# A change to a kernel

A Trainium2 kernel in raw Bass. Each change is traced through the code before it is run; then its result is given, and at the end why.

## The inputs

From the reference program:

~~~python
kernel_name = 'mk_prb_d1_jaxref_r8_3a9162'
~~~

The reference program's inputs, by name, type and shape:

~~~text
L0_attn_x: float32 [8, 512, 128]
L0_attn_norm_w: float32 [128]
L0_attn_in_proj_w: float32 [512, 128]
L0_attn_conv_w: float32 [256, 1, 4]
L0_attn_conv_b: float32 [256]
L0_attn_x_proj_w: float32 [40, 256]
L0_attn_dt_proj_w: float32 [256, 8]
L0_attn_dt_proj_b: float32 [256]
L0_attn_A_log: float32 [256, 16]
L0_attn_D_param: float32 [256]
L0_attn_out_proj_w: float32 [128, 256]
L0_ffn_w_router: float32 [8, 128]
L0_ffn_w_gate: float32 [8, 128, 352]
L0_ffn_w_up: float32 [8, 128, 352]
L0_ffn_w_down: float32 [8, 352, 128]
~~~

## The kernel

This version passes the check below. Parts that the changes do not touch are left out, as marked.

~~~python
import numpy as np
import concourse.bass as bass
from concourse import mybir
from contextlib import ExitStack
FP32 = mybir.dt.float32
BF16 = mybir.dt.bfloat16
ALU = mybir.AluOpType
ACT = mybir.ActivationFunctionType
AX = mybir.AxisListType
def build(nc, x, norm_w, w_in, conv_w, conv_b, x_proj, x_proj_r, dt_proj, dt_b, a_log, d_par, w_out,
          w_router, w_gate, w_up, w_down, ident, rank8, before, steps, pick, x_slots, y_slots, out):
    P = 128
    NB, T, H = 8, 512, 128
    TT = T // P
    NT = NB * TT
    NH = 2
    C = NH * P
    S = 16
    K = conv_w.shape[0]
    R = dt_proj.shape[0]
    E, F = w_gate.shape[0], w_gate.shape[2]
    FC = [(f, min(128, F - f)) for f in range(0, F, 128)]
    NJ = 72
    assert NJ * P >= 2 * NT * P + E * (P - 1) and x_slots.shape[0] == (NJ + 1) * P
    MB = NJ // (NB - 2)
    KB = 96
    NXS = 4
    ND = 4
    NG = 8
    LN_EPS = 1e-5
    RMS_EPS = float(np.finfo(np.float32).eps)
    ST_LN, ST_RMS, ST_NORM, ST_TOP, ST_SEL, ST_SLOT, ST_TILE = 7, 15, 20, 33, 34, 55, 58
    ctx = ExitStack()
    with ctx:
        def sb(name, shape, dt=FP32):
            return ctx.enter_context(nc.sbuf_tensor(name, shape, dt))
        def sem(name):
            return ctx.enter_context(nc.semaphore(name))
        id_sb = sb("id_sb", [P, P])
# ... lines 40 to 50 left out
        d_sb = sb("d_sb", [P, NH])
        wo_sb = sb("wo_sb", [P, NH, H])
        wr_sb = sb("wr_sb", [P, E])
        wg_sb = sb("wg_sb", [P, E, F])
        wu_sb = sb("wu_sb", [P, E, F])
        wd_sb = sb("wd_sb", [P, E, 3, H])
        x_sb = sb("x_sb", [P, NT, H])
        tmp = [sb(f"tmp{i}", [P, NT]) for i in range(4)]
        mean = sb("mean", [P, NT])
# ... lines 60 to 73 left out
        base = sb("base", [P, E])
        slot = sb("slot", [P, 2, NT], mybir.dt.int32)
        tsum = sb("tsum", [1, NJ])
        texp = sb("texp", [1, NJ], mybir.dt.int32)
        acc = x_sb
        xs = [sb(f"xs{i}", [P, H]) for i in range(NXS)]
        xT = [sb(f"xT{i}", [P, P]) for i in range(2)]
        th = sb("th", [P, F])
        ga = sb("ga", [P, F])
        hid = sb("hid", [P, F])
        hidT = sb("hidT", [P, len(FC), P])
        ys = [sb(f"ys{i}", [P, H]) for i in range(2)]
        u_sb = [sb(f"u_sb{i}", [P, NH, T]) for i in range(2)]
        zs_sb = sb("zs_sb", [P, NH, T])
# ... lines 88 to 123 left out
        bank = [ctx.enter_context(nc.psum_tensor(f"bank{i}", [P, 512], FP32)) for i in range(8)]
        DBU = bank[0:2]
        HT = [bank[2 + q][:, :].rearrange("p (a c) -> p a c", a=2) for q in range(2)]
        YB = bank[2:4]
        FB = bank[4:6]
        GB, UB = bank[6], bank[7]
        XB = bank[1]
        XO = len(FC) * P
        TB = (bank[0:2], bank[6:8])
        names = """in_small in_taps in_x0 in_x1 in_x2 in_x3 in_moe fill w_scaled ones rk_mm scat xs_in0 xs_in1
                   xs_in2 xs_in3 xt_mm xt_rdy th_rdy ga_rdy hid_rdy hq_mm hq_rdy dn_mm ys_rdy ys_out0 ys_out1 gat0
                   gat1 gat2 gat3 gat4 gat5 gat6 gat7 comb dbuT_a sp_corr a_ready stats_bn st rms_rt xn_w xh_w
                   xn_pe xnT_a xh_pe xhT_c lgmm exp_rt x_pad acc_w g_mm u_mm bct_rdy bb_mm bb_cp dbu_p pick_rdy
                   pick_dve br_mm br_hi br_rem br_mid br_rdy dbu_rdy da_rdy h_rdy ht_rdy y_acc xc_mm u_rdy v_mm
                   v_out bc_mm bc_rdy z_mm z_rdy sp_exp sp_ln sp_rem sp_w z_th wdt_mm wdt_rdy delta_rdy du_rdy
                   dut_mm dut_rdy yb_mm g_sum g_rdy o_mm o_rdy o_out""".split()
        s = {k: sem(k) for k in names}
        BEGIN = {"o_mm": 1, "hid_rdy": 1, "hq_rdy": 1, "dn_mm": 1, "u_mm": 1, "ga_rdy": 1, "hq_mm": 1, "ys_rdy": 1,
                 "ys_out0": 16, "ys_out1": 16, "xh_pe": 2, "xn_pe": 2, "xnT_a": 2, "xhT_c": 2, "lgmm": 2 * TT, "bb_cp": 2, "dbu_p": 4}
        def begin(eng, *mine):
            for name in mine:
                eng.sem_inc(s[name], BEGIN[name])
        def wait(eng, name, val):
            val = val + BEGIN.get(name, 0)
            if isinstance(val, int) and val <= 0:
                return
            eng.wait_ge(s[name], val)
        MOE = [k for k in range(S) if k % 4 != 3]
        assert len(MOE) == MB and MB % NXS == 0
        def tile_of(b, k):
            return (b - 1) * MB + sum(m < k for m in MOE)
        def par_of(k):
            return sum(m < k for m in MOE) % 2
        def half_of(b, k):
            return (b - 1) * (MB // 2) + sum(m < k for m in MOE) // 2
        MSTEPS = (NB - 2) * S
        Z_STEP = {8: 1, 11: 0}
# ... lines 161 to 163 left out
        SMALL = 16 * 16
        NX, XT = 4, NT // 4
        zblk = g_sb[:, 0, 0:P]
        @block.sync
        def _(sp):
            begin(sp, "ys_out0", "ys_out1")
            for i in range(NX):
                sp.dma_start(x_sb[:, i * XT:(i + 1) * XT, :], x_v[:, i * XT:(i + 1) * XT, :]).then_inc(s[f"in_x{i}"], 16)
            sp.wait_ge(s["ones"], 3)
            sp.wait_ge(s["in_small"], SMALL)
            sp.wait_ge(s[f"in_x{NX - 1}"], 16)
            sp.dma_start(x_slots.rearrange("(p a) h -> p (a h)", p=P).rearrange("p (r c) -> p r c", c=P),
                         zblk[:, :].unsqueeze(1).to_broadcast([P, NJ + 1, P])).then_inc(s["fill"], 16)
            sp.dma_start(wg_sb[:, :, :], w_gate.rearrange("e h f -> h e f")).then_inc(s["in_moe"], 16)
            sp.dma_start(wu_sb[:, :, :], w_up.rearrange("e h f -> h e f")).then_inc(s["in_moe"], 16)
            for c, (f0, fn) in enumerate(FC):
                sp.dma_start(wd_sb[0:fn, :, c, :], w_down[:, f0:f0 + fn, :].rearrange("e f h -> f e h")).then_inc(s["in_moe"], 16)
            def load(j, i):
                wait(sp, "xt_mm", j - NXS + 1)
                sp.dma_start(xs[i][:, :], x_slots[bass.ds(j * P, P), :]).then_inc(s[f"xs_in{i}"], 16)
            def store(j, q):
                wait(sp, "ys_rdy", j + 1)
                sp.dma_start(y_slots[bass.ds(j * P, P), :], ys[q][:, :]).then_inc(s[f"ys_out{q}"], 16)
            sp.wait_ge(s["scat"], 16 * 2 * NT)
            for i in range(NXS):
                load(i, i)
            with sp.Fori(1, NJ // NXS) as n:
                for i in range(NXS):
                    load(NXS * n + i, i)
                    store(NXS * (n - 1) + i, i % 2)
            load(NJ, 0)
            for i in range(NXS):
                store(NJ - NXS + i, i % 2)
            for b in range(NB):
                if b < NB - 1:
                    sp.wait_ge(s["comb"], 2 * TT * (b + 1))
                else:
                    sp.wait_ge(s["o_rdy"], NB)
                sp.dma_start(out_v[:, b * TT:(b + 1) * TT, :], acc[:, b * TT:(b + 1) * TT, :]).then_inc(s["o_out"], 16)
            sp.wait_ge(s["o_out"], 16 * NB)
        def remainder(eng, ops, b, halves=(0, 1)):
            eng.wait_ge(s["sp_corr"], b + 1)
            for hf in halves:
                ops.tensor_tensor(sp_m[:, hf, :], sp_m[:, hf, :], sp_y[:, hf, :], ALU.subtract).then_inc(s["sp_rem"], 1)
# ... lines 208 to 219 left out
        def gate(eng, ops, b, halves=(0, 1)):
            for hf in halves:
                eng.wait_ge(s["g_sum"], 2 * b + hf + 1)
                if hf == 0:
                    eng.wait_ge(s["z_rdy"], 2 * b + 2)
                ops.tensor_tensor(g_sb[:, hf, :], g_sb[:, hf, :], zs_sb[:, hf, :], ALU.mult).then_inc(s["g_rdy"], 1)
        @block.scalar
        def _(act):
            begin(act, "hq_rdy", "ys_rdy", "xnT_a", "xhT_c", "bb_cp")
            for dst, src in ((id_sb[:, :], ident), (rank_sb[:, :], rank8), (nw_sb[:, :], norm_w), (win_sb[:, :], w_in),
                             (cb_sb[:, :], conv_b), (dtb_sb[:, :], dt_b), (d_sb[:, :], d_par), (dtw_sb[:, :], dt_proj),
                             (wr_sb[:, :], w_router), (xp_sb[:, :, :], x_proj), (xr_sb[:, :], x_proj_r), (wo_sb[:, :, :], w_out),
                             (a_sb[:, :, :], a_log), (before_sb[:, :], before), (steps_sb[:, :], steps), (pick_sb[:, :], pick)):
                act.dma_start(dst, src).then_inc(s["in_small"], 16)
            act.wait_ge(s["in_small"], SMALL)
            nc.scalar.activation(a_sb[:, :, :], a_sb[:, :, :], ACT.Exp).then_inc(s["a_ready"], 1)
# ... lines 236 to 248 left out
            def xh_out(b, q):
                wait(act, "xh_pe", b + 1)
                nc.scalar.activation(xhT[:, bass.ds(b, 1), K - 1:], TB[q][1][:, :], ACT.Copy).then_inc(s["xhT_c"], 1)
# ... lines 252 to 272 left out
            def scaled(b, k):
                q = b % 2
                if b == 0:
                    wait(act, "dbu_rdy", 2 * (k - 1))
                    if k == 0:
                        act.wait_ge(s["dut_rdy"], 2)
                elif k < 4:
                    act.wait_ge(s["h_rdy"], 2 * (b * S + k - 1))
                    act.wait_ge(s["dut_rdy"], 4)
                else:
                    act.wait_ge(s["dbu_rdy"], 2 * (S + k - 3))
                for t in range(TT):
                    last = nc.scalar.activation(dbuT[k % 2][:, t, :], duT[:, t, :], ACT.Copy,
                                                scale=bc_sb[q][:, t, k:k + 1])
                last.then_inc(s["dbuT_a"], 1)
# ... lines 288 to 292 left out
            def b_copy(b, k):
                m = (b - 1) * S + k
                act.wait_ge(s["bb_mm"], m + 1)
                wait(act, "dbu_p", 2 * (m - 1))
                nc.scalar.activation(b_all[:, k % 2, :], DBU[0][:, :], ACT.Copy).then_inc(s["bb_cp"], 1)
            BEHIND = (3, 4, 5, 6, 7, 11, 12, 13, 15)
            def step(b, q, k, more, moe, edge):
                ahead = (b, q, k + 2) if k + 2 < S else (b + 1, 1 - q, k + 2 - S) if more else None
                here, prev = moe and k in MOE, moe and k - 1 in MOE
                behind = k in BEHIND
                if not edge and not behind:
                    b_copy(ahead[0], ahead[2])
                if here:
                    slots_out(b, k)
                if ahead and not behind:
                    decay(*ahead)
                if edge and k == 0 and not more:
                    wait(act, "dbu_p", 2 * (MSTEPS + 2))
                    input_turned(1)
                if edge and k + 1 < S and (more or k > 0):
                    scaled(b, k + 1)
                if here:
                    gate_out(b, k)
                if prev:
                    hidden_out(b, k)
                if not edge and behind:
                    b_copy(ahead[0], ahead[2])
                if ahead and behind:
                    decay(*ahead)
                if k in Z_STEP:
                    z_gate(b, k)
                if prev:
                    out_out(b, k)
                if more:
                    front(b + 1, 1 - q, k)
# ... lines 328 to 333 left out
            def slots_out(b, k):
                j, q = tile_of(b, k) + 1, 1 - par_of(k)
                act.wait_ge(s["xt_mm"], j + 1)
                nc.scalar.activation(xT[q][:, :], XB[:, XO:XO + P], ACT.Copy).then_inc(s["xt_rdy"], 1)
            def gate_out(b, k):
                j = tile_of(b, k)
                act.wait_ge(s["g_mm"], j + 1)
                wait(act, "ga_rdy", j)
                nc.scalar.activation(th[:, :], GB[:, 0:F], ACT.Tanh, scale=0.5).then_inc(s["th_rdy"], 1)
            def hidden_out(b, k):
                j = tile_of(b, k)
                wait(act, "hq_mm", j)
                wait(act, "dn_mm", j - 1)
                nc.scalar.activation(hidT[:, :, :].rearrange("p c t -> p (c t)"), XB[:, 0:len(FC) * P],
                                     ACT.Copy).then_inc(s["hq_rdy"], 1)
            def out_out(b, k):
                j, q = tile_of(b, k), par_of(k - 1)
                wait(act, "dn_mm", j)
                wait(act, f"ys_out{q}", 16 * half_of(b, k - 1))
                nc.scalar.activation(ys[q][:, :], XB[:, 0:H], ACT.Copy).then_inc(s["ys_rdy"], 1)
            def front(b, q, k):
                if k == 3:
                    wait(act, "g_sum", 2 * (b - 1))
                    wait(act, "du_rdy", 2 * (b - 1))
                    for hf in range(NH):
                        act.wait_ge(s["xc_mm"], 2 * b + hf + 1)
                        nc.scalar.activation(u_sb[q][:, hf, :], FB[hf][:, :], ACT.Silu,
                                             bias=cb_sb[:, hf:hf + 1]).then_inc(s["u_rdy"], 1)
                if k in (5, 6):
                    hf = k - 5
                    if hf == 0:
                        wait(act, "delta_rdy", 2 * b)
                    act.wait_ge(s["v_mm"], 2 * b + hf + 1)
                    nc.scalar.activation(sp_m[:, hf, :], FB[hf][:, :], ACT.Relu, bias=dtb_sb[:, hf:hf + 1])
                    nc.scalar.activation(sp_y[:, hf, :], FB[hf][:, :], ACT.Abs,
                                         bias=dtb_sb[:, hf:hf + 1]).then_inc(s["v_out"], 1)
                    act.wait_ge(s["v_out"], 2 * b + hf + 1)
                    nc.scalar.activation(sp_y[:, hf, :], sp_y[:, hf, :], ACT.Exp, scale=-1.0).then_inc(s["sp_exp"], 1)
                if k == 7:
                    act.wait_ge(s["br_mm"], b + 1)
                    nc.scalar.activation(bct, FB[0][0:2 * S, :], ACT.Copy).then_inc(s["bct_rdy"], 1)
                    if not isinstance(b, int) or b > 0:
                        nc.scalar.activation(b_row[q][:, :], FB[0][0:KB, :], ACT.Copy).then_inc(s["br_hi"], 1)
                if k == 11:
                    act.wait_ge(s["sp_w"], b + 1)
                    nc.scalar.activation(sp_l[:, :, :], sp_d[:, :, :], ACT.Ln).then_inc(s["sp_ln"], 1)
                if k == 9:
                    act.wait_ge(s["bc_mm"], b + 1)
                    nc.scalar.activation(bc_sb[q][:, :, :], FB[0][:, :].rearrange("p (t c) -> p t c", t=TT)[:, :, 0:2 * S],
                                         ACT.Copy).then_inc(s["bc_rdy"], 1)
                    if not isinstance(b, int) or b > 0:
                        act.wait_ge(s["br_rem"], b)
                        nc.scalar.activation(b_row[q][32:64, :], b_rem[32:64, :], ACT.Copy)
                        nc.scalar.activation(b_mid[64:96, :], b_rem[64:96, :], ACT.Copy).then_inc(s["br_mid"], 1)
# ... lines 388 to 416 left out
        def _(pool):
            begin(pool, "dbu_p")
            with nc.allow_non_contiguous_dma(reason="taps over all partitions"):
                pool.dma_start(cw_sb[:, :, :].rearrange("p k c -> p (k c)"),
                               conv_w.rearrange("(a k) c -> a (k c)", a=1).to_broadcast([P, K * C])).then_inc(s["in_taps"], 16)
            nc.gpsimd.memset(xhT[:, :, 0:K - 1], 0.0).then_inc(s["x_pad"], 1)
            nc.gpsimd.memset(xb_sb[:, :, :], 0.0).then_inc(s["pick_rdy"], 1)
            nc.gpsimd.memset(bct_full[:, 2 * P + NT * 6:], 0.0).then_inc(s["x_pad"], 1)
            nc.gpsimd.memset(ones_sb[:, :], 1.0).then_inc(s["ones"], 1)
            nc.gpsimd.memset(zero_sb[:, :], 0.0).then_inc(s["ones"], 1)
            nc.gpsimd.memset(zblk, 0.0).then_inc(s["ones"], 1)
            pool.wait_ge(s["in_small"], SMALL)
            pool.wait_ge(s["in_taps"], 16)
            pool.wait_ge(s["a_ready"], 1)
            nc.gpsimd.tensor_scalar(a_sb[:, :, :], a_sb[:, :, :], -1.0, 1.0, ALU.mult, ALU.mult).then_inc(s["w_scaled"], 1)
            nc.gpsimd.tensor_scalar(wz_sb[:, :], win_sb[:, C:2 * C], nw_sb[:, 0:1], 1.0, ALU.mult, ALU.mult).then_inc(s["w_scaled"], 1)
            nc.gpsimd.tensor_scalar(wo_sb[:, :, :], wo_sb[:, :, :], 0.5, 1.0, ALU.mult, ALU.mult).then_inc(s["w_scaled"], 1)
            nc.gpsimd.tensor_scalar(wk_sb[:, 0, :], win_sb[:, 0:C], nw_sb[:, 0:1], 1.0, ALU.mult, ALU.mult).then_inc(s["w_scaled"], 1)
            pool.wait_ge(s["w_scaled"], 4)
            for k in range(K - 1, -1, -1):
                nc.gpsimd.tensor_tensor(wk_sb[:, k, :], wk_sb[:, 0, :], cw_sb[:, k, :], ALU.mult).then_inc(s["w_scaled"], 1)
# ... lines 438 to 445 left out
            def scaled(b, q, k):
                m, n = (b - 1) * S + k, b * S + k
                if k == 0:
                    pool.wait_ge(s["du_rdy"], 2 * b + 2)
                wait(pool, "bb_cp", m + 1)
                pool.wait_ge(s["h_rdy"], 2 * (n - 1))
                for hf in range(NH):
                    nc.gpsimd.tensor_tensor(dbu[k % 2][:, hf, :], du[q][:, hf, :], b_all[:, k % 2, :],
                                            ALU.mult).then_inc(s["dbu_p"], 1)
            def step(b, q, k, more, back, edge):
                if not edge:
                    if k + 1 < S:
                        scaled(b, q, k + 1)
                    else:
                        scaled(b + 1, 1 - q, 0)
                elif not more and k == 0:
                    scaled(b, q, 1)
                if back and more and k in (2, 3):
                    gate(pool, nc.gpsimd, b - 1, (k - 2,))
                if more:
                    front(b + 1, 1 - q, k)
            def front(b, q, k):
                if k in (9, 10):
                    remainder(pool, nc.gpsimd, b, (k - 9,))
                if k in (12, 13):
                    softplus(pool, nc.gpsimd, b, q, (k - 12,))
                if k in (13, 14):
                    input_scale(pool, nc.gpsimd, b, q, (k - 13,))
# ... lines 474 to 504 left out
        def _(dve):
            begin(dve, "hid_rdy", "ga_rdy")
            cnt = [0]
            def st(ins):
                cnt[0] += 1
                ins.then_inc(s["st"], 1)
                dve.wait_ge(s["st"], cnt[0])
# ... lines 512 to 568 left out
            st(nc.vector.tensor_scalar(p2[:, :], p2[:, :], 0.5, None, ALU.mult))
            dve.wait_ge(s["rk_mm"], 2)
            flat = lambda v: v[:, :, :].rearrange("p n e -> p (n e)")
            st(nc.vector.tensor_copy(flat(rank), bank[2][:, 0:NT * E]))
            st(nc.vector.tensor_copy(flat(tot), bank[2][:, NT * E:2 * NT * E]))
            dve.wait_ge(s["ones"], 2)
            for e in range(E):
                last = nc.vector.tensor_tensor_scan(incl[:, :, e], tot[:, :, e], zero_sb[:, :], 0.0, ALU.add, ALU.add)
            st(last)
# ... lines 578 to 592 left out
            st(nc.vector.tensor_tensor(tkey[:, :, :], ends[0:1, :].unsqueeze(1).to_broadcast([1, NJ, E]),
                                       steps_sb[0:1, NT:].unsqueeze(2).to_broadcast([1, NJ, E]), ALU.is_le))
            st(nc.vector.tensor_reduce(tsum[:, :], tkey[:, :, :], AX.X, ALU.add))
            st(nc.vector.tensor_scalar(texp[:, :], tsum[:, :], float(E - 1), None, ALU.min))
            assert cnt[0] == ST_TILE, cnt
            dve.wait_ge(s["acc_w"], NB)
            def scans(b, k):
# ... lines 600 to 634 left out
            def store(b):
                wait(dve, "o_mm", b + 1)
                a_b = acc[:, bass.ds(b * TT, TT), :]
                nc.vector.tensor_tensor(a_b, GB[:, :].rearrange("p (t c) -> p t c", t=TT), a_b,
                                        ALU.add).then_inc(s["o_rdy"], 1)
            def experts(b, k):
                j = tile_of(b, k)
                dve.wait_ge(s["th_rdy"], j + 1)
                wait(dve, "hid_rdy", j)
                nc.vector.scalar_tensor_tensor(ga[:, :], th[:, :], 1.0, GB[:, 0:F], ALU.add, ALU.mult).then_inc(s["ga_rdy"], 1)
                wait(dve, "ga_rdy", j + 1)
                wait(dve, "u_mm", j + 1)
                wait(dve, "hq_mm", j)
                nc.vector.tensor_tensor(hid[:, :], ga[:, :], UB[:, 0:F], ALU.mult).then_inc(s["hid_rdy"], 1)
            def combine(n):
                if n < NT - TT:
                    dve.wait_ge(s["o_rdy"], n // TT + 1)
                for c, p in enumerate((p1, p2)):
                    for m in (n, n + 1):
                        if c:
                            dve.wait_ge(s["comb"], 2 * n + 1 + m - n)
                        else:
                            dve.wait_ge(s[f"gat{m % NG}"], 32 * (m // NG + 1))
                        nc.vector.scalar_tensor_tensor(acc[:, m, :], yg[m % NG][:, c, :], p[:, m:m + 1], acc[:, m, :],
                                                       ALU.mult, ALU.add).then_inc(s["comb"], 1)
# ... lines 660 to 665 left out
            LATE = (4, 12)
            def step(b, q, k, more, back, moe):
                scans(b, k)
                if moe and k - 1 in LATE:
                    experts(b, k - 1)
                if back and k == 1:
                    skip(b - 1, 1 - q)
                if back and not more and k == 2:
                    gate(dve, nc.vector, b - 1)
                if back and k == (4 if more else 7):
                    store(b - 1)
                if k > 0:
                    sums(b, q, k - 1)
                elif back:
                    sums(b - 1, 1 - q, S - 1)
                if moe and k in MOE and k not in LATE:
                    experts(b, k)
                if more and k == 7:
                    soft(b + 1)
                if k in Z_STEP:
                    z_gate(b, k)
                if more and k in (8, 10):
                    b_rest(b + 1, 1 - q, k)
                if isinstance(b, int) and b == 0:
                    if k == 9:
                        remainder(dve, nc.vector, 1)
                    if k == 12:
                        softplus(dve, nc.vector, 1, 1)
                    if k == 13:
                        input_scale(dve, nc.vector, 1, 1)
                if not more and k > 1:
                    combine(2 * k - 4)
# ... lines 698 to 729 left out
            store(NB - 1)
        @block.tensor
        def _(pe):
            begin(pe, "o_mm", "dn_mm", "u_mm", "hq_mm", "xh_pe", "xn_pe", "lgmm")
            MM = nc.tensor.matmul
            pe.wait_ge(s["in_small"], SMALL)
            def xn_turn(b, q):
                for t in range(TT):
                    pe.wait_ge(s["xn_w"], b * TT + t + 1)
                    if t == 0:
                        wait(pe, "xnT_a", b - 1)
                    last = nc.tensor.transpose(TB[q][0][:, t * P:(t + 1) * P], xn_all[:, b * TT + t, :], id_sb[:, :])
                last.then_inc(s["xn_pe"], 1)
# ... lines 743 to 775 left out
            def b_spread(b, q, k):
                m = (b - 1) * S + k
                if k == 0:
                    pe.wait_ge(s["br_rdy"], b)
                wait(pe, "bb_cp", m)
                MM(DBU[0][:, :], pick_bf[:, k, :], b_row[q][:, :], start=True, stop=True).then_inc(s["bb_mm"], 1)
# ... lines 782 to 792 left out
            def h_turn(b, k, parts=(0, 1)):
                n = b * S + k
                pe.wait_ge(s["h_rdy"], 2 * n + 2)
                if k == 0:
                    wait(pe, "g_sum", 2 * b)
                for i in parts:
                    wait(pe, "y_acc", TT * (n - 1) + 2 * i + 2)
                    for t in (2 * i, 2 * i + 1):
                        for hf in range(NH):
                            last = nc.tensor.transpose(HT[i][:, t % 2, hf * P:(hf + 1) * P], h_sb[k % 2][:, hf, t * P:(t + 1) * P], id_sb[:, :])
                    last.then_inc(s["ht_rdy"], 1)
            TAPS = {0: ((0, 0), (0, 1), (0, 2), (0, 3)), 1: ((1, 0),), 2: ((1, 1), (1, 2), (1, 3))}
            def front(b, q, k):
                for hf, tap in TAPS.get(k, ()):
                    if hf == 0 and tap == 0 and (not isinstance(b, int) or b > 0):
                        if isinstance(b, int):
                            pe.wait_ge(s["dut_rdy"], 2)
                        else:
                            pe.wait_ge(s["z_rdy"], 2 * (b - 1))
                    last = MM(FB[hf][:, :], wk_sb[:, tap, hf * P:(hf + 1) * P], xhT[:, bass.ds(b, 1), tap:tap + T],
                              start=(tap == 0), stop=(tap == K - 1))
                    if tap == K - 1:
                        last.then_inc(s["xc_mm"], 1)
                if k in (4, 5):
                    hf = k - 4
                    if hf == 0:
                        pe.wait_ge(s["u_rdy"], 2 * b + 2)
                        pe.wait_ge(s["wdt_rdy"], 1)
                    for c in range(NH):
                        last = MM(FB[hf][:, :], wdt_sb[:, c, hf * P:(hf + 1) * P], u_sb[q][:, c, :], start=(c == 0), stop=(c == 1))
                    last.then_inc(s["v_mm"], 1)
                if k == 7:
                    pe.wait_ge(s["v_out"], 2 * b + 1)
                    for hf in range(NH):
                        last = MM(FB[0][0:KB, :], xb_sb[:, hf, :], u_sb[q][:, hf, :], start=(hf == 0), stop=(hf == 1))
                    last.then_inc(s["br_mm"], 1)
                if k == 9:
                    pe.wait_ge(s["bct_rdy"], b + 1)
                    if not isinstance(b, int) or b > 0:
                        pe.wait_ge(s["br_rem"], b)
                    for t in range(TT):
                        last = nc.tensor.transpose(FB[0][:, t * P:(t + 1) * P], bct_full[:, t * P:(t + 1) * P], id_sb[:, :])
                    last.then_inc(s["bc_mm"], 1)
# ... lines 836 to 846 left out
            def y_turn(b):
                pe.wait_ge(s["y_acc"], TT * S * (b + 1))
                for hf in range(NH):
                    for t in range(TT):
                        last = nc.tensor.transpose(YB[hf][:, t * P:(t + 1) * P], y_sb[:, t, hf * P:(hf + 1) * P], id_sb[:, :])
                    last.then_inc(s["yb_mm"], 1)
            def project(b):
                pe.wait_ge(s["g_rdy"], 2 * b + 2)
                for t in range(TT):
                    for hf in range(NH):
                        last = MM(GB[:, t * H:(t + 1) * H], g_sb[:, hf, t * P:(t + 1) * P], wo_sb[:, hf, :],
                                  start=(hf == 0), stop=(hf == 1))
                last.then_inc(s["o_mm"], 1)
            def hidden_turn(j):
                wait(pe, "hid_rdy", j)
                for c, (f0, fn) in enumerate(FC):
                    last = nc.tensor.transpose(XB[0:fn, c * P:(c + 1) * P], hid[:, f0:f0 + fn], id_sb[:, :])
                last.then_inc(s["hq_mm"], 1)
            def slots_turn(j, i, rounds):
                pe.wait_ge(s[f"xs_in{i}"], 16 * (rounds + 1))
                nc.tensor.transpose(XB[:, XO:XO + P], xs[i][:, :], id_sb[:, :]).then_inc(s["xt_mm"], 1)
            def expert(j):
                return nc.tensor.value_load(texp[0:1, bass.ds(j, 1)], min_val=0, max_val=E - 1)
            def down(j, e):
                wait(pe, "hq_rdy", j)
                for c, (f0, fn) in enumerate(FC):
                    last = MM(XB[:, 0:H], hidT[0:fn, c, :], wd_sb[0:fn, bass.ds(e, 1), c, :], start=(c == 0),
                              stop=(c == len(FC) - 1))
                last.then_inc(s["dn_mm"], 1)
            def gate(j, q, e):
                pe.wait_ge(s["xt_rdy"], j + 1)
                wait(pe, "ga_rdy", j)
                MM(GB[:, 0:F], xT[q][:, :], wg_sb[:, bass.ds(e, 1), :], start=True, stop=True).then_inc(s["g_mm"], 1)
            def up(j, q, e):
                wait(pe, "hid_rdy", j)
                MM(UB[:, 0:F], xT[q][:, :], wu_sb[:, bass.ds(e, 1), :], start=True, stop=True).then_inc(s["u_mm"], 1)
            def step(b, q, k, more, back, moe, edge, e_prev):
                here, prev = moe and k in MOE, moe and k - 1 in MOE
                j = tile_of(b, k)
                e_here = expert(j) if here else None
                h_at = (b, k - 1) if k > 0 else (b - 1, S - 1) if back else None
                if back and k == 1:
                    h_at = None
                if not edge:
                    b_spread(b if k + 2 < S else b + 1, q if k + 2 < S else 1 - q, (k + 2) % S)
                elif back and k == 0:
                    input_turn(b, q)
                elif k > 1 or not back:
                    dbu_turn(b, k)
                if back and k == 1:
                    y_turn(b - 1)
                if h_at:
                    h_turn(*h_at, (0,))
                if here:
                    wait(pe, "ys_rdy", j - 1 if prev else j)
                    pe.wait_ge(s["xt_rdy"], j + 1)
                    i_next = sum(m < k for m in MOE) + 1
                    slots_turn(j + 1, i_next % NXS, (b - 1) * (MB // NXS) + i_next // NXS)
                if h_at:
                    h_turn(*h_at, (1,))
                if here:
                    if k == 4:
                        pe.wait_ge(s["o_rdy"], b)
                    gate(j, par_of(k), e_here)
                if prev:
                    if here:
                        pe.wait_ge(s["xt_rdy"], j + 2)
                    else:
                        wait(pe, "ys_rdy", j - 1)
                    hidden_turn(j)
                if here:
                    up(j, par_of(k), e_here)
                if back and k == 1:
                    h_turn(b, 0)
                if prev and not here:
                    down(j, e_prev)
                if more and k != 4:
                    front(b + 1, 1 - q, k)
                if k + 1 in Z_STEP:
                    z_mm(b, k, more)
                if back and k == (3 if more else 6):
                    project(b - 1)
                if prev and here:
                    down(j, e_prev)
                if more and k == 4:
                    front(b + 1, 1 - q, k)
                return e_here
            def batch(b, q, more, back, moe, edge):
                e = None
                for k in range(S):
                    e = step(b, q, k, more, back, moe, edge, e)
            pe.wait_ge(s["w_scaled"], 8)
            pe.wait_ge(s["x_pad"], 2)
            pe.wait_ge(s["pick_rdy"], 4)
            wait(pe, "xhT_c", 1)
            for k in range(4):
                front(0, 0, k)
# ... lines 944 to 961 left out
            slots_turn(0, 0, 0)
            b_spread(1, 1, 0)
            b_spread(1, 1, 1)
            pe.wait_ge(s["in_moe"], 16 * (2 + len(FC)))
            with pe.Fori(0, (NB - 2) // 2) as j:
                batch(2 * j + 1, 1, True, True, True, False)
                batch(2 * j + 2, 0, True, True, True, False)
            batch(NB - 1, 1, False, True, False, True)
            h_turn(NB - 1, S - 1)
            y_turn(NB - 1)
            project(NB - 1)
_IN = ["x", "norm_w", "w_in", "conv_w", "conv_b", "x_proj", "x_proj_r", "dt_proj", "dt_b", "a_log", "d_par", "w_out",
       "w_router", "w_gate", "w_up", "w_down", "ident", "rank8", "before", "steps", "pick"]
def kernel(L0_attn_x, L0_attn_norm_w, L0_attn_in_proj_w, L0_attn_conv_w, L0_attn_conv_b, L0_attn_x_proj_w,
           L0_attn_dt_proj_w, L0_attn_dt_proj_b, L0_attn_A_log, L0_attn_D_param, L0_attn_out_proj_w,
           L0_ffn_w_router, L0_ffn_w_gate, L0_ffn_w_up, L0_ffn_w_down):
    import concourse.bacc as bacc
    from concourse.bass_utils import run_bass_kernel_spmd
    def halves(a):
        a = np.asarray(a)
        return a.reshape(2, 128, -1).transpose(1, 0, 2)
    arrays = {
        "x": np.asarray(L0_attn_x).reshape(4096, 128),
        "norm_w": np.asarray(L0_attn_norm_w).reshape(128, 1),
        "w_in": np.asarray(L0_attn_in_proj_w).T,
# ... lines 987 to 993 left out
        "d_par": halves(L0_attn_D_param)[:, :, 0],
        "w_out": halves(np.asarray(L0_attn_out_proj_w).T),
        "w_router": np.asarray(L0_ffn_w_router).T,
        "w_gate": np.asarray(L0_ffn_w_gate),
        "w_up": np.asarray(L0_ffn_w_up),
        "w_down": np.asarray(L0_ffn_w_down),
        "ident": np.eye(128, dtype=np.float32),
        "rank8": np.tile(8.0 - np.arange(8, dtype=np.float32), (128, 1)),
        "before": np.triu(np.ones((128, 128), np.float32), 1),
        "steps": np.tile(np.concatenate([128 * np.arange(32), np.arange(72)]).astype(np.float32), (128, 1)),
    }
    arrays["pick"] = np.tile(np.eye(32, 16, dtype=np.float32), (3, 1))
    nc = bacc.Bacc("TRN2", target_bir_lowering=False, num_devices=1)
    sent, args = {}, []
    for name in _IN:
        a = np.ascontiguousarray(arrays[name])
        sent[f"in_{name}"] = a
        args.append(nc.dram_tensor(f"in_{name}", a.shape, mybir.dt.from_np(a.dtype), kind="ExternalInput").ap())
    out = nc.dram_tensor("out", (4096, 128), FP32, kind="ExternalOutput").ap()
    x_slots = nc.dram_tensor("x_slots", (73 * 128, 128), FP32, kind="Internal").ap()
    y_slots = nc.dram_tensor("y_slots", (72 * 128, 128), FP32, kind="Internal").ap()
    build(nc, *args, x_slots, y_slots, out)
    r = run_bass_kernel_spmd(nc, [sent], core_ids=[0])
    return r.results[0]["out"].reshape(8, 512, 128)
~~~

## The check

Each version is built for the chip and then run in the instruction-level simulator with its race detector on. The run must end, and the outputs must be finite and agree with the reference within bounds. A version can fail by a data race, a semaphore race, a deadlock, NaN or inf, wrong values, a read of memory that it has not written, or a refusal by the build. The simulator fills memory that was never written with NaN and refuses most reads of bytes that still belong to an earlier tile.

## Change 1, to the kernel above

~~~diff
--- before.py
+++ after.py
@@ -8,7 +8,7 @@
 ACT = mybir.ActivationFunctionType
 AX = mybir.AxisListType
 def build(nc, x, norm_w, w_in, conv_w, conv_b, x_proj, x_proj_r, dt_proj, dt_b, a_log, d_par, w_out,
-          w_router, w_gate, w_up, w_down, ident, rank8, before, steps, pick, x_slots, y_slots, out):
+          w_router, w_gu, w_dn, ident, rank8, before, steps, pick, x_slots, y_slots, out):
     P = 128
     NB, T, H = 8, 512, 128
     TT = T // P
@@ -18,13 +18,17 @@
     S = 16
     K = conv_w.shape[0]
     R = dt_proj.shape[0]
-    E, F = w_gate.shape[0], w_gate.shape[2]
-    FC = [(f, min(128, F - f)) for f in range(0, F, 128)]
+    E, F = w_gu.shape[0], w_gu.shape[2] // 2
+    NF = 3
+    FS = F // NF
+    FW = F - (NF - 1) * FS
+    FN = [FS] * (NF - 1) + [FW]
     NJ = 72
-    assert NJ * P >= 2 * NT * P + E * (P - 1) and x_slots.shape[0] == (NJ + 1) * P
+    assert NJ * P >= 2 * NT * P + E * (P - 1) and x_slots.shape[0] == (NJ + 4) * P
     MB = NJ // (NB - 2)
     KB = 96
     NXS = 4
+    NW = 3
     ND = 4
     NG = 8
     LN_EPS = 1e-5
@@ -51,9 +55,8 @@
         d_sb = sb("d_sb", [P, NH])
         wo_sb = sb("wo_sb", [P, NH, H])
         wr_sb = sb("wr_sb", [P, E])
-        wg_sb = sb("wg_sb", [P, E, F])
-        wu_sb = sb("wu_sb", [P, E, F])
-        wd_sb = sb("wd_sb", [P, E, 3, H])
+        wgu_sb = [sb(f"wgu_sb{i}", [P, 2 * F]) for i in range(NW)]
+        wd_sb = [sb(f"wd_sb{i}", [P, NF, H]) for i in range(NW)]
         x_sb = sb("x_sb", [P, NT, H])
         tmp = [sb(f"tmp{i}", [P, NT]) for i in range(4)]
         mean = sb("mean", [P, NT])
@@ -74,14 +77,13 @@
         base = sb("base", [P, E])
         slot = sb("slot", [P, 2, NT], mybir.dt.int32)
         tsum = sb("tsum", [1, NJ])
-        texp = sb("texp", [1, NJ], mybir.dt.int32)
+        texp = sb("texp", [1, NJ + NW], mybir.dt.int32)
         acc = x_sb
         xs = [sb(f"xs{i}", [P, H]) for i in range(NXS)]
         xT = [sb(f"xT{i}", [P, P]) for i in range(2)]
-        th = sb("th", [P, F])
-        ga = sb("ga", [P, F])
-        hid = sb("hid", [P, F])
-        hidT = sb("hidT", [P, len(FC), P])
+        th = sb("th", [FW, NF * P])
+        ga = sb("ga", [FW, NF * P])
+        hid = [sb(f"hid{i}", [FW, NF * P]) for i in range(2)]
         ys = [sb(f"ys{i}", [P, H]) for i in range(2)]
         u_sb = [sb(f"u_sb{i}", [P, NH, T]) for i in range(2)]
         zs_sb = sb("zs_sb", [P, NH, T])
@@ -128,17 +130,17 @@
         FB = bank[4:6]
         GB, UB = bank[6], bank[7]
         XB = bank[1]
-        XO = len(FC) * P
+        XO = NF * P
         TB = (bank[0:2], bank[6:8])
-        names = """in_small in_taps in_x0 in_x1 in_x2 in_x3 in_moe fill w_scaled ones rk_mm scat xs_in0 xs_in1
-                   xs_in2 xs_in3 xt_mm xt_rdy th_rdy ga_rdy hid_rdy hq_mm hq_rdy dn_mm ys_rdy ys_out0 ys_out1 gat0
+        names = """in_small in_taps in_x0 in_x1 in_x2 in_x3 w_in0 w_in1 w_in2 fill w_scaled ones rk_mm scat xs_in0 xs_in1
+                   xs_in2 xs_in3 xt_mm xt_rdy th_rdy ga_rdy hid_rdy dn_mm ys_rdy ys_out0 ys_out1 gat0
                    gat1 gat2 gat3 gat4 gat5 gat6 gat7 comb dbuT_a sp_corr a_ready stats_bn st rms_rt xn_w xh_w
                    xn_pe xnT_a xh_pe xhT_c lgmm exp_rt x_pad acc_w g_mm u_mm bct_rdy bb_mm bb_cp dbu_p pick_rdy
                    pick_dve br_mm br_hi br_rem br_mid br_rdy dbu_rdy da_rdy h_rdy ht_rdy y_acc xc_mm u_rdy v_mm
                    v_out bc_mm bc_rdy z_mm z_rdy sp_exp sp_ln sp_rem sp_w z_th wdt_mm wdt_rdy delta_rdy du_rdy
                    dut_mm dut_rdy yb_mm g_sum g_rdy o_mm o_rdy o_out""".split()
         s = {k: sem(k) for k in names}
-        BEGIN = {"o_mm": 1, "hid_rdy": 1, "hq_rdy": 1, "dn_mm": 1, "u_mm": 1, "ga_rdy": 1, "hq_mm": 1, "ys_rdy": 1,
+        BEGIN = {"o_mm": 1, "hid_rdy": 1, "dn_mm": 2, "u_mm": 1, "ga_rdy": 1, "ys_rdy": 1,
                  "ys_out0": 16, "ys_out1": 16, "xh_pe": 2, "xn_pe": 2, "xnT_a": 2, "xhT_c": 2, "lgmm": 2 * TT, "bb_cp": 2, "dbu_p": 4}
         def begin(eng, *mine):
             for name in mine:
@@ -169,31 +171,34 @@
             begin(sp, "ys_out0", "ys_out1")
             for i in range(NX):
                 sp.dma_start(x_sb[:, i * XT:(i + 1) * XT, :], x_v[:, i * XT:(i + 1) * XT, :]).then_inc(s[f"in_x{i}"], 16)
-            sp.wait_ge(s["ones"], 3)
+            sp.wait_ge(s["ones"], 4)
             sp.wait_ge(s["in_small"], SMALL)
             sp.wait_ge(s[f"in_x{NX - 1}"], 16)
             sp.dma_start(x_slots.rearrange("(p a) h -> p (a h)", p=P).rearrange("p (r c) -> p r c", c=P),
-                         zblk[:, :].unsqueeze(1).to_broadcast([P, NJ + 1, P])).then_inc(s["fill"], 16)
-            sp.dma_start(wg_sb[:, :, :], w_gate.rearrange("e h f -> h e f")).then_inc(s["in_moe"], 16)
-            sp.dma_start(wu_sb[:, :, :], w_up.rearrange("e h f -> h e f")).then_inc(s["in_moe"], 16)
-            for c, (f0, fn) in enumerate(FC):
-                sp.dma_start(wd_sb[0:fn, :, c, :], w_down[:, f0:f0 + fn, :].rearrange("e f h -> f e h")).then_inc(s["in_moe"], 16)
+                         zblk[:, :].unsqueeze(1).to_broadcast([P, NJ + NXS, P])).then_inc(s["fill"], 16)
             def load(j, i):
                 wait(sp, "xt_mm", j - NXS + 1)
                 sp.dma_start(xs[i][:, :], x_slots[bass.ds(j * P, P), :]).then_inc(s[f"xs_in{i}"], 16)
             def store(j, q):
                 wait(sp, "ys_rdy", j + 1)
                 sp.dma_start(y_slots[bass.ds(j * P, P), :], ys[q][:, :]).then_inc(s[f"ys_out{q}"], 16)
+            def weights(j, i):
+                wait(sp, "dn_mm", j - NW + 1)
+                e = sp.value_load(texp[0:1, bass.ds(j, 1)], min_val=0, max_val=E - 1)
+                sp.dma_start(wgu_sb[i][:, :], w_gu[bass.ds(e, 1), :, :].rearrange("a p f -> p (a f)")).then_inc(s[f"w_in{i}"], 16)
+                sp.dma_start(wd_sb[i][:, :, :].rearrange("p c h -> p (c h)"),
+                             w_dn[bass.ds(e, 1), :, :].rearrange("a p f -> p (a f)")).then_inc(s[f"w_in{i}"], 16)
+            sp.wait_ge(s["st"], ST_TILE)
+            for i in range(NW):
+                weights(i, i)
             sp.wait_ge(s["scat"], 16 * 2 * NT)
             for i in range(NXS):
                 load(i, i)
-            with sp.Fori(1, NJ // NXS) as n:
-                for i in range(NXS):
-                    load(NXS * n + i, i)
-                    store(NXS * (n - 1) + i, i % 2)
-            load(NJ, 0)
-            for i in range(NXS):
-                store(NJ - NXS + i, i % 2)
+            with sp.Fori(0, NJ // MB) as n:
+                for i in range(MB):
+                    load(MB * n + i + NXS, i % NXS)
+                    store(MB * n + i, i % 2)
+                    weights(MB * n + i + NW, i % NW)
             for b in range(NB):
                 if b < NB - 1:
                     sp.wait_ge(s["comb"], 2 * TT * (b + 1))
@@ -225,7 +230,7 @@
                 ops.tensor_tensor(g_sb[:, hf, :], g_sb[:, hf, :], zs_sb[:, hf, :], ALU.mult).then_inc(s["g_rdy"], 1)
         @block.scalar
         def _(act):
-            begin(act, "hq_rdy", "ys_rdy", "xnT_a", "xhT_c", "bb_cp")
+            begin(act, "ys_rdy", "xnT_a", "xhT_c", "bb_cp")
             for dst, src in ((id_sb[:, :], ident), (rank_sb[:, :], rank8), (nw_sb[:, :], norm_w), (win_sb[:, :], w_in),
                              (cb_sb[:, :], conv_b), (dtb_sb[:, :], dt_b), (d_sb[:, :], d_par), (dtw_sb[:, :], dt_proj),
                              (wr_sb[:, :], w_router), (xp_sb[:, :, :], x_proj), (xr_sb[:, :], x_proj_r), (wo_sb[:, :, :], w_out),
@@ -313,8 +318,6 @@
                     scaled(b, k + 1)
                 if here:
                     gate_out(b, k)
-                if prev:
-                    hidden_out(b, k)
                 if not edge and behind:
                     b_copy(ahead[0], ahead[2])
                 if ahead and behind:
@@ -339,13 +342,7 @@
                 j = tile_of(b, k)
                 act.wait_ge(s["g_mm"], j + 1)
                 wait(act, "ga_rdy", j)
-                nc.scalar.activation(th[:, :], GB[:, 0:F], ACT.Tanh, scale=0.5).then_inc(s["th_rdy"], 1)
-            def hidden_out(b, k):
-                j = tile_of(b, k)
-                wait(act, "hq_mm", j)
-                wait(act, "dn_mm", j - 1)
-                nc.scalar.activation(hidT[:, :, :].rearrange("p c t -> p (c t)"), XB[:, 0:len(FC) * P],
-                                     ACT.Copy).then_inc(s["hq_rdy"], 1)
+                nc.scalar.activation(th[:, :], GB[0:FW, 0:NF * P], ACT.Tanh, scale=0.5).then_inc(s["th_rdy"], 1)
             def out_out(b, k):
                 j, q = tile_of(b, k), par_of(k - 1)
                 wait(act, "dn_mm", j)
@@ -424,6 +421,7 @@
             nc.gpsimd.memset(bct_full[:, 2 * P + NT * 6:], 0.0).then_inc(s["x_pad"], 1)
             nc.gpsimd.memset(ones_sb[:, :], 1.0).then_inc(s["ones"], 1)
             nc.gpsimd.memset(zero_sb[:, :], 0.0).then_inc(s["ones"], 1)
+            nc.gpsimd.memset(texp[:, NJ:], 0).then_inc(s["ones"], 1)
             nc.gpsimd.memset(zblk, 0.0).then_inc(s["ones"], 1)
             pool.wait_ge(s["in_small"], SMALL)
             pool.wait_ge(s["in_taps"], 16)
@@ -571,7 +569,7 @@
             flat = lambda v: v[:, :, :].rearrange("p n e -> p (n e)")
             st(nc.vector.tensor_copy(flat(rank), bank[2][:, 0:NT * E]))
             st(nc.vector.tensor_copy(flat(tot), bank[2][:, NT * E:2 * NT * E]))
-            dve.wait_ge(s["ones"], 2)
+            dve.wait_ge(s["ones"], 3)
             for e in range(E):
                 last = nc.vector.tensor_tensor_scan(incl[:, :, e], tot[:, :, e], zero_sb[:, :], 0.0, ALU.add, ALU.add)
             st(last)
@@ -593,7 +591,7 @@
             st(nc.vector.tensor_tensor(tkey[:, :, :], ends[0:1, :].unsqueeze(1).to_broadcast([1, NJ, E]),
                                        steps_sb[0:1, NT:].unsqueeze(2).to_broadcast([1, NJ, E]), ALU.is_le))
             st(nc.vector.tensor_reduce(tsum[:, :], tkey[:, :, :], AX.X, ALU.add))
-            st(nc.vector.tensor_scalar(texp[:, :], tsum[:, :], float(E - 1), None, ALU.min))
+            st(nc.vector.tensor_scalar(texp[:, 0:NJ], tsum[:, :], float(E - 1), None, ALU.min))
             assert cnt[0] == ST_TILE, cnt
             dve.wait_ge(s["acc_w"], NB)
             def scans(b, k):
@@ -641,11 +639,11 @@
                 j = tile_of(b, k)
                 dve.wait_ge(s["th_rdy"], j + 1)
                 wait(dve, "hid_rdy", j)
-                nc.vector.scalar_tensor_tensor(ga[:, :], th[:, :], 1.0, GB[:, 0:F], ALU.add, ALU.mult).then_inc(s["ga_rdy"], 1)
+                nc.vector.scalar_tensor_tensor(ga[:, :], th[:, :], 1.0, GB[0:FW, 0:NF * P], ALU.add, ALU.mult).then_inc(s["ga_rdy"], 1)
                 wait(dve, "ga_rdy", j + 1)
                 wait(dve, "u_mm", j + 1)
-                wait(dve, "hq_mm", j)
-                nc.vector.tensor_tensor(hid[:, :], ga[:, :], UB[:, 0:F], ALU.mult).then_inc(s["hid_rdy"], 1)
+                wait(dve, "dn_mm", j - 1)
+                nc.vector.tensor_tensor(hid[par_of(k)][:, :], ga[:, :], UB[0:FW, 0:NF * P], ALU.mult).then_inc(s["hid_rdy"], 1)
             def combine(n):
                 if n < NT - TT:
                     dve.wait_ge(s["o_rdy"], n // TT + 1)
@@ -730,7 +728,7 @@
             store(NB - 1)
         @block.tensor
         def _(pe):
-            begin(pe, "o_mm", "dn_mm", "u_mm", "hq_mm", "xh_pe", "xn_pe", "lgmm")
+            begin(pe, "o_mm", "dn_mm", "u_mm", "xh_pe", "xn_pe", "lgmm")
             MM = nc.tensor.matmul
             pe.wait_ge(s["in_small"], SMALL)
             def xn_turn(b, q):
@@ -857,33 +855,32 @@
                         last = MM(GB[:, t * H:(t + 1) * H], g_sb[:, hf, t * P:(t + 1) * P], wo_sb[:, hf, :],
                                   start=(hf == 0), stop=(hf == 1))
                 last.then_inc(s["o_mm"], 1)
-            def hidden_turn(j):
-                wait(pe, "hid_rdy", j)
-                for c, (f0, fn) in enumerate(FC):
-                    last = nc.tensor.transpose(XB[0:fn, c * P:(c + 1) * P], hid[:, f0:f0 + fn], id_sb[:, :])
-                last.then_inc(s["hq_mm"], 1)
             def slots_turn(j, i, rounds):
                 pe.wait_ge(s[f"xs_in{i}"], 16 * (rounds + 1))
                 nc.tensor.transpose(XB[:, XO:XO + P], xs[i][:, :], id_sb[:, :]).then_inc(s["xt_mm"], 1)
-            def expert(j):
-                return nc.tensor.value_load(texp[0:1, bass.ds(j, 1)], min_val=0, max_val=E - 1)
-            def down(j, e):
-                wait(pe, "hq_rdy", j)
-                for c, (f0, fn) in enumerate(FC):
-                    last = MM(XB[:, 0:H], hidT[0:fn, c, :], wd_sb[0:fn, bass.ds(e, 1), c, :], start=(c == 0),
-                              stop=(c == len(FC) - 1))
+            def down(j, q, i):
+                wait(pe, "hid_rdy", j)
+                wait(pe, "ys_rdy", j - 1)
+                for c in range(NF):
+                    last = MM(XB[:, 0:H], hid[q][0:FN[c], c * P:(c + 1) * P], wd_sb[i][0:FN[c], c, :], start=(c == 0), stop=(c == NF - 1))
                 last.then_inc(s["dn_mm"], 1)
-            def gate(j, q, e):
+            def gate(j, q, i, rounds):
                 pe.wait_ge(s["xt_rdy"], j + 1)
+                pe.wait_ge(s[f"w_in{i}"], 32 * (rounds + 1))
                 wait(pe, "ga_rdy", j)
-                MM(GB[:, 0:F], xT[q][:, :], wg_sb[:, bass.ds(e, 1), :], start=True, stop=True).then_inc(s["g_mm"], 1)
-            def up(j, q, e):
+                for c in range(NF):
+                    last = MM(GB[0:FW, c * P:(c + 1) * P], wgu_sb[i][:, c * FS:c * FS + FW], xT[q][:, :], start=True, stop=True)
+                last.then_inc(s["g_mm"], 1)
+            def up(j, q, i):
                 wait(pe, "hid_rdy", j)
-                MM(UB[:, 0:F], xT[q][:, :], wu_sb[:, bass.ds(e, 1), :], start=True, stop=True).then_inc(s["u_mm"], 1)
-            def step(b, q, k, more, back, moe, edge, e_prev):
+                for c in range(NF):
+                    last = MM(UB[0:FW, c * P:(c + 1) * P], wgu_sb[i][:, F + c * FS:F + c * FS + FW], xT[q][:, :], start=True, stop=True)
+                last.then_inc(s["u_mm"], 1)
+            def step(b, q, k, more, back, moe, edge):
                 here, prev = moe and k in MOE, moe and k - 1 in MOE
                 j = tile_of(b, k)
-                e_here = expert(j) if here else None
+                m = sum(i < k for i in MOE)
+                rounds = (b - 1) * (MB // NW) + m // NW
                 h_at = (b, k - 1) if k > 0 else (b - 1, S - 1) if back else None
                 if back and k == 1:
                     h_at = None
@@ -898,28 +895,21 @@
                 if h_at:
                     h_turn(*h_at, (0,))
                 if here:
-                    wait(pe, "ys_rdy", j - 1 if prev else j)
                     pe.wait_ge(s["xt_rdy"], j + 1)
-                    i_next = sum(m < k for m in MOE) + 1
+                    i_next = m + 1
                     slots_turn(j + 1, i_next % NXS, (b - 1) * (MB // NXS) + i_next // NXS)
                 if h_at:
                     h_turn(*h_at, (1,))
                 if here:
                     if k == 4:
                         pe.wait_ge(s["o_rdy"], b)
-                    gate(j, par_of(k), e_here)
-                if prev:
-                    if here:
-                        pe.wait_ge(s["xt_rdy"], j + 2)
-                    else:
-                        wait(pe, "ys_rdy", j - 1)
-                    hidden_turn(j)
+                    gate(j, par_of(k), m % NW, rounds)
                 if here:
-                    up(j, par_of(k), e_here)
+                    up(j, par_of(k), m % NW)
                 if back and k == 1:
                     h_turn(b, 0)
                 if prev and not here:
-                    down(j, e_prev)
+                    down(j, par_of(k - 1), (m - 1) % NW)
                 if more and k != 4:
                     front(b + 1, 1 - q, k)
                 if k + 1 in Z_STEP:
@@ -927,14 +917,12 @@
                 if back and k == (3 if more else 6):
                     project(b - 1)
                 if prev and here:
-                    down(j, e_prev)
+                    down(j, par_of(k - 1), (m - 1) % NW)
                 if more and k == 4:
                     front(b + 1, 1 - q, k)
-                return e_here
             def batch(b, q, more, back, moe, edge):
-                e = None
                 for k in range(S):
-                    e = step(b, q, k, more, back, moe, edge, e)
+                    step(b, q, k, more, back, moe, edge)
             pe.wait_ge(s["w_scaled"], 8)
             pe.wait_ge(s["x_pad"], 2)
             pe.wait_ge(s["pick_rdy"], 4)
@@ -962,7 +950,6 @@
             slots_turn(0, 0, 0)
             b_spread(1, 1, 0)
             b_spread(1, 1, 1)
-            pe.wait_ge(s["in_moe"], 16 * (2 + len(FC)))
             with pe.Fori(0, (NB - 2) // 2) as j:
                 batch(2 * j + 1, 1, True, True, True, False)
                 batch(2 * j + 2, 0, True, True, True, False)
@@ -971,7 +958,7 @@
             y_turn(NB - 1)
             project(NB - 1)
 _IN = ["x", "norm_w", "w_in", "conv_w", "conv_b", "x_proj", "x_proj_r", "dt_proj", "dt_b", "a_log", "d_par", "w_out",
-       "w_router", "w_gate", "w_up", "w_down", "ident", "rank8", "before", "steps", "pick"]
+       "w_router", "w_gu", "w_dn", "ident", "rank8", "before", "steps", "pick"]
 def kernel(L0_attn_x, L0_attn_norm_w, L0_attn_in_proj_w, L0_attn_conv_w, L0_attn_conv_b, L0_attn_x_proj_w,
            L0_attn_dt_proj_w, L0_attn_dt_proj_b, L0_attn_A_log, L0_attn_D_param, L0_attn_out_proj_w,
            L0_ffn_w_router, L0_ffn_w_gate, L0_ffn_w_up, L0_ffn_w_down):
@@ -980,6 +967,13 @@
     def halves(a):
         a = np.asarray(a)
         return a.reshape(2, 128, -1).transpose(1, 0, 2)
+    def thirds(a):
+        a = np.asarray(a)
+        out = np.zeros((8, 128, 3, 128), a.dtype)
+        for c in range(3):
+            n = 117 + (c == 2)
+            out[:, 0:n, c] = a[:, 117 * c:117 * c + n]
+        return out.reshape(8, 128, 384)
     arrays = {
         "x": np.asarray(L0_attn_x).reshape(4096, 128),
         "norm_w": np.asarray(L0_attn_norm_w).reshape(128, 1),
@@ -994,9 +988,8 @@
         "d_par": halves(L0_attn_D_param)[:, :, 0],
         "w_out": halves(np.asarray(L0_attn_out_proj_w).T),
         "w_router": np.asarray(L0_ffn_w_router).T,
-        "w_gate": np.asarray(L0_ffn_w_gate),
-        "w_up": np.asarray(L0_ffn_w_up),
-        "w_down": np.asarray(L0_ffn_w_down),
+        "w_gu": np.concatenate([np.asarray(L0_ffn_w_gate), np.asarray(L0_ffn_w_up)], axis=2),
+        "w_dn": thirds(L0_ffn_w_down),
         "ident": np.eye(128, dtype=np.float32),
         "rank8": np.tile(8.0 - np.arange(8, dtype=np.float32), (128, 1)),
         "before": np.triu(np.ones((128, 128), np.float32), 1),
@@ -1010,7 +1003,7 @@
         sent[f"in_{name}"] = a
         args.append(nc.dram_tensor(f"in_{name}", a.shape, mybir.dt.from_np(a.dtype), kind="ExternalInput").ap())
     out = nc.dram_tensor("out", (4096, 128), FP32, kind="ExternalOutput").ap()
-    x_slots = nc.dram_tensor("x_slots", (73 * 128, 128), FP32, kind="Internal").ap()
+    x_slots = nc.dram_tensor("x_slots", (76 * 128, 128), FP32, kind="Internal").ap()
     y_slots = nc.dram_tensor("y_slots", (72 * 128, 128), FP32, kind="Internal").ap()
     build(nc, *args, x_slots, y_slots, out)
     r = run_bass_kernel_spmd(nc, [sent], core_ids=[0])
~~~

### Trace

1. Hunks in order.
 - The signature takes `w_gu`, `w_dn`. `FC` becomes `NF=3`, `FS`, `FW`, `FN`, and `NW=3`.
 - `wgu_sb[3]`, `wd_sb[3]` replace the resident weights. `texp` gains 3 columns, `th/ga/hid` become `[FW, 384]`, and `hidT` goes.
 - Semaphores `w_in0..2` come; `in_moe`, `hq_mm`, `hq_rdy` go. `dn_mm` begins at 2.
 - SP: `ones` 4, a wider fill, `weights`, and one loop of `NJ // MB` trips.
 - ACT: `hidden_out` goes and `th` changes shape.
 - Pool: a `texp` memset. DVE: `ones` 3, `hid[par]`, a wait on `dn_mm`.
 - PE: `hidden_turn` goes; gate and up are in three chunks; `down` reads `hid`; waits move. The host arrays and `x_slots` (76 blocks) follow.

2. Shapes. `thirds` places 117, 117 and 118 rows, so F = 352, FS = 117, FW = 118. Gate chunk c reads columns `c*FS:c*FS+FW`: 0:118, 117:235, 234:352. Up adds F, and its last chunk ends at 704 = 2F. The surplus row 117 of chunks 0 and 1 is excluded in `down` by `hid[q][0:FN[c], ...]`, and `wd_sb[i][0:FN[c], c, :]` selects the matching rows. The product is hidden transposed: `hid` as lhsT gives tokens by H in `XB[:, 0:H]`. All 118 x 384 elements of GB and UB are written before `th`, `ga` and `hid` read them. The arithmetic holds.

3. PSUM flags. Each gate chunk is start and stop, so a cleared bit costs nothing. The three `down` matmuls run consecutively with start only on c = 0, and no transpose into XB comes between them. Accumulation is right.

4. Are indices in range? Last SP trip n = 5, i = 11: `load(75)`, `store(71)`, `weights(74)`. `x_slots` holds blocks 0..75, `texp` columns 0..74, and columns 72..74 are zeroed by Pool. SP takes `ones` 4 and `st` >= ST_TILE before its first `value_load`, so every byte is written. The fill has 76 x 128 elements per partition, matching `NJ + NXS`.

5. Weight slots. `weights(j)` waits `dn_mm` >= j-3+1+2 = j. With 2 from the begin, j = 3 needs tile 0's down. The last, j = 74, needs 2 + 72 = 74, which is reached. Gate waits `32 * (rounds + 1)`; for b = 1, m = 3 that is slot 0, rounds 1, 64. Both DMAs of round 0 were consumed before round 1 issues, so counts cannot mix.

6. `hid` pairs. DVE waits `dn_mm` >= j+1: tile j-2 down, the last reader of the same parity. `down(j)` in the code is tile j-1: `hid_rdy` >= j+1 means tiles 0..j-1 are written. `ys_rdy` >= j means outputs 0..j-2 were copied, so overwriting `XB[:, 0:H]` is ordered.

7. Deadlock? Gate of tile j needs `weights(j)`, issued in SP trip item j-3 after `store(j-3)`, whose down lies steps earlier on PE. `slots_turn(j+1)` needs `load(j+1)`, item j-3, behind `weights(j-1)` in item j-4. At down of tile j-1, `up(j)` already waited for its `hid`, whose DVE wait is only on tile j-2. No printed cycle.

8. Removed waits. Three go with `hidden_turn` and `slots_turn`: `wait(pe, "ys_rdy", j - 1 if prev else j)` before `slots_turn`, `pe.wait_ge(s["xt_rdy"], j + 2)` when here, and the `hq` pair. Byte overlap is gone, but XB is still one bank: down uses columns 0:128, slots 384:512, all four quadrants. The Trainium skill's PSUM page states that a TensorE write and a ScalarE read of one bank and quadrant collide even at disjoint columns.

9. Is `slots_turn(j+1)` ordered after ACT's `out_out` of the latest down? Take b = 1, PE step 2: j = 2, so `slots_turn(3)`. Tile 0's down ran late in PE step 1, and ACT's `out_out` in step 1 reads `XB[:, 0:H]`. PE's waits before the transpose:
 - `b_spread` for k = 4: `bb_cp` >= 6, met by `b_copy` of index 3, at the head of ACT step 1, before `out_out`.
 - `h_turn(1,(0,))`: `h_rdy` and `y_acc`, from the scan work; `decay` for that k is called in an earlier ACT step (its body is left out).
 - `xt_rdy` >= 3: `slots_out` of tile 2, also in ACT step 1 ahead of `out_out`.
 - `xs_in3` >= 16: a preload with no store before it.
 None follows `out_out` of tile 0. The old line asked `ys_rdy` >= 2, exactly that copy. The new `ys_rdy` wait is in `down`, after the transpose.

10. Does a middle trip close it through SP? `load(j+1)` follows `store(j-4)`, so it proves output j-4 only; `out_out` of j-2 stays open. At PE step 4, the prior down was in step 3, and ACT 3 is in `BEHIND` with `b_copy` still before `out_out`; the old demand of `ys_rdy` for tile j-1 is absent too.

11. Second place: down of tile j-1 against `slots_out` of tile j+1 in the same step. PE issues `slots_turn(j+1)`, then gate, up, `down`. `down` holds `hid_rdy` j+1 and `ys_rdy` j. The copy j-2 precedes `slots_out(j+1)` on ACT, and `hid` of tile j-1 rests on an earlier `th`. So a PE write of XB and ACT's read of `XB[:, XO:XO + P]` have no order; `xt_rdy` >= j+2 used to give it.

12. GB and UB: gate waits `ga_rdy`, up waits `hid_rdy`, and DVE reads GB after `th_rdy`. At k = 3 `project` follows a down that waited `hid_rdy`. These banks remain ordered.

13. Operand rules: ACT and DVE read PSUM at partition 0, fp32; SP loads its own register; resident SBUF shrinks. The left-out bodies `scans`, `decay`, `dbu_turn` and `sums` show no claim either way.

14. Weighing: values, counts and bounds hold. The faults are two missing orders on bank 1 between PE writes and ACT reads, the first at b = 1, from the first expert steps. Bytes are disjoint, so only bank-level detection catches it, and scan waits may separate the accesses in time; that is the uncertainty. The forecast is a PSUM bank conflict.

Verdict before the run: it fails with a data race (chance of passing: 35 in 100).

### Result

The version failed with a data race.

~~~text
PsumBankConflict: PSUM bank conflict (core 0): PE WRITE(bank1) and the earlier Activation READ(bank1) both use PSUM bank 1, partitions 0-31, and nothing orders them: the earlier instruction is Activation instruction #208 and engine PE is only synchronized with Activation instructions through #206.
Prior Instruction I-1020 : ACT Activation wait:S[xt_mm]>=R[Activation_tmp_1017] out=[dt.float32@xT0_set:[[128, 128], [1, 128]]] in=[dt.float32@bank1_set+384:[[512, 128], [1, 128]], 0, 1, 0] func=ActivationFunctionType.Copy  update:S[xt_rdy]++1
Current Instruction I-6448 :  PE Matmult wait:S[ys_rdy]>=R[PE_tmp_6319] out=[dt.float32@bank1_set:[[512, 128], [1, 128]]] in=[dt.float32@wd_sb0_set:[[384, 117], [1, 128]], dt.float32@hid0_set:[[384, 117], [1, 128]]] start_tensor_calc=True stop_tensor_calc=False tile_size=(128, 128) tile_position=(0, 0) 
~~~

## Trying a fix

Step 11 found it: the down of tile 0 (`hid0`, `wd_sb0`) writes bank 1 against Activation #208, the `xT0` copy of tile 2, with PE synchronized only through #206. Restore `xt_rdy` >= j + 2 before that down, and the `ys_rdy` wait of steps 9 and 10.

~~~diff
--- before.py
+++ after.py
@@ -897,4 +897,5 @@
                 if here:
                     pe.wait_ge(s["xt_rdy"], j + 1)
+                    wait(pe, "ys_rdy", j - 1 if prev else j)
                     i_next = m + 1
                     slots_turn(j + 1, i_next % NXS, (b - 1) * (MB // NXS) + i_next // NXS)
@@ -918,4 +919,5 @@
                     project(b - 1)
                 if prev and here:
+                    pe.wait_ge(s["xt_rdy"], j + 2)
                     down(j, par_of(k - 1), (m - 1) % NW)
                 if more and k == 4:
~~~

The first wait puts every slots transpose behind the copy of the latest down; the second puts each down behind the same step's `slots_out`. That copy needs only the transpose PE already issued, and the awaited output belongs to the previous ACT step, so no cycle shows in the printed lines. The counts match the passing kernel's. The risk is another fault in the new weight stream, or a left-out wait that the removed `hq` pair used to support. Chance of passing: 88 in 100.

The patched version passed the check.

The run confirms that the two waits together clear the reported conflict; neither was run alone, and nothing ran on a chip. The patch cures the fault. Two forecast claims are false. "needs only the transpose" omits `b_copy`, ahead of `slots_out` on ACT at k = 1. "belongs to the previous ACT step" fails at k = 5: that output is copied in step 3.

## Why change 1 failed

The deciding rule, in the message and in the Trainium skill's PSUM page, is per bank and group of 32 partitions. That page measures collisions at disjoint columns, so a chip can be harmed when the two accesses overlap in time. Before the change the order was given twice: by the `xt_rdy` wait ahead of `hidden_turn`, and by `hq_rdy` in `down`, incremented by `hidden_out` after `slots_out` on ACT.

The trace in hindsight. Step 11 decided it: it names exactly the reported pair and the lost `xt_rdy` >= j+2. One detail is false. Step 7 says that the `hid` awaited at the down of tile j-1 rests, on DVE, on tile j-2. That `hid` belongs to tile j-1, so by the count in step 6 DVE waits for tile j-3. The step's conclusion, no printed cycle, is unharmed. Step 9 described another pair, `slots_turn(3)` against `out_out` of tile 0, first possible one step later; it leans on `scans` and `decay`, which are left out, so it remains likely and was not shown by a run. The patched version removes it: the restored `ys_rdy` wait there is 1 + 1 = 2, tile 0's copy. That line would not have cured the reported pair, since at j = 1 it asks only 1. The doubt in step 14, whether bank-level checking catches disjoint columns, is settled for the simulator.

To carry over. When a pipeline stage is removed, list the waits that stood in it and check each remaining access of one engine against the other engines' accesses, reads and writes alike, to the same PSUM bank and 32-partition quadrant, even where columns are disjoint. Evaluate the surviving waits at the first trip, begin increments included.
